# A change to a kernel

A Trainium2 kernel in Tile. Each change is traced through the code before it is run; then its result is given, and at the end why.

## The inputs

From the reference program:

~~~python
kernel_name = 'mk_conv_attn_hybrid_d2_conv_nhwc96_b0d37e'
~~~

The reference program's inputs, by name, type and shape:

~~~text
x: float32 [4, 64, 64, 96]
L0_conv_ln_gamma: float32 [96]
L0_conv_ln_beta: float32 [96]
L0_conv_W_in: float32 [96, 4896]
L0_conv_b_in: float32 [4896]
L0_conv_W_out: float32 [96, 96]
L0_conv_b_out: float32 [96]
L1_attn_Wqkv: float32 [96, 288]
L1_attn_bqkv: float32 [288]
L1_attn_Wff: float32 [96, 96]
L1_attn_bff: float32 [96]
L1_ffn_W1: float32 [384, 96]
L1_ffn_b1: float32 [384]
L1_ffn_W2: float32 [96, 384]
L1_ffn_b2: float32 [96]
~~~

## The kernel

This version passes the check below. Lines that stand in the diff are not repeated here, as marked.

~~~python
from contextlib import ExitStack
import concourse.bass as bass
import concourse.tile as tile
from concourse import mybir
from concourse.masks import make_identity
from concourse._compat import with_exitstack
F32 = mybir.dt.float32
F32R = mybir.dt.float32r
F16 = mybir.dt.float16
F8 = mybir.dt.float8e5
AF = mybir.ActivationFunctionType
ALU = mybir.AluOpType
AX = mybir.AxisListType
P = 128
B, H, W, C = 4, 64, 64, 96
L = H * W
S = 16
CA = C + 1
# ... lines 19 to 26 stand in the diff
D = C // HEADS
# ... lines 28 to 33 stand in the diff
    tc: tile.TileContext,
    x: bass.AP,
    ln_gamma: bass.AP,
    ln_beta: bass.AP,
    w_in: bass.AP,
    b_in: bass.AP,
    w_out: bass.AP,
    b_out: bass.AP,
    wqkv: bass.AP,
    bqkv: bass.AP,
    wff: bass.AP,
    bff: bass.AP,
    w1: bass.AP,
    b1: bass.AP,
    w2: bass.AP,
    b2: bass.AP,
    out: bass.AP,
):
    nc = tc.nc
    PSUM = bass.MemoryType.PSUM
# ... lines 54 to 72 stand in the diff
        load_x(0, i)
    ident = const.tile([P, P], F32, name="ident")
    make_identity(nc, ident)
    ones = const.tile([P, P], F32, name="ones")
    nc.gpsimd.memset(ones, 1.0)
    mhalf = const.tile([P, G], F32, name="mhalf")
    nc.gpsimd.memset(mhalf, -0.5)
    fold = const.tile([P, 32], F32, name="fold")
# ... lines 81 to 90 stand in the diff
        out=hmask, in_=hmask, compare_op=ALU.is_ge, fill=0.0, base=0,
        pattern=[[-D, HEADS], [0, D]], channel_multiplier=1,
    )
    nc.gpsimd.affine_select(
        out=hmask, in_=hmask, compare_op=ALU.is_ge, fill=0.0, base=D - 1,
        pattern=[[D, HEADS], [0, D]], channel_multiplier=-1,
    )
    gam = const.tile([C, 1], F32, name="gam")
    nc.scalar.dma_start(gam, ln_gamma.unsqueeze(1))
    bet = const.tile([C, 1], F32, name="bet")
    nc.scalar.dma_start(bet, ln_beta.unsqueeze(1))
    prologue = ExitStack()
    stage = prologue.enter_context(tc.tile_pool(name="stage", bufs=1))
    def split_weights(dst, src, lo_engine):
        nc.scalar.copy(dst[0:C, 0], src)
        lo_engine.tensor_tensor(dst[0:C, 1], src, dst[0:C, 0].bitcast(F32), ALU.subtract)
        v = dst.bitcast(F32)
        nc.sync.dma_start(v[C:P, 0], v[64:C, 0])
# ... lines 109 to 114 stand in the diff
        nc.scalar.dma_start(b_dug[:, k : k + 1], b_in[k * C : (k + 1) * C].unsqueeze(1))
# ... lines 116 to 123 stand in the diff
        row = stage.tile([1, C * S], F32, tag="row", name=f"row_{c0}")
        nc.scalar.dma_start(row, b_in[c0 : c0 + C * S].unsqueeze(0))
        rowp = stage.tile([1, NCG, S, 32], F32, tag="rowp", name=f"rowp_{c0}")
        nc.gpsimd.tensor_copy(rowp, row.rearrange("k (g c s) -> k g s c", g=NCG, s=S))
        per_cg = []
        for cg in range(NCG):
            t = const.tile([P, 3, NSH * P], F32R, tag=f"w{k}{cg}", name=f"w{k}{cg}")
            src = raw[:, cg * 32 * S : (cg + 1) * 32 * S].rearrange("k (c s) -> k s c", s=S)
            split_weights(
                t.rearrange("k n (s c) -> k n s c", s=S), src, nc.vector if cg % 2 else nc.gpsimd
            )
# ... lines 135 to 146 stand in the diff
    nc.scalar.dma_start(w_o[C:CA, :], b_out.unsqueeze(0))
    w_qkv = const.tile([CA, 3 * C], F32, name="w_qkv")
    nc.scalar.dma_start(w_qkv[0:C, :], wqkv)
    nc.scalar.dma_start(w_qkv[C:CA, :], bqkv.unsqueeze(0))
    w_ff = const.tile([C, C], F32, name="w_ff")
    nc.scalar.dma_start(w_ff, wff)
# ... lines 153 to 159 stand in the diff
    nc.scalar.dma_start(kvff[C:CA, :], bff.unsqueeze(0))
    w1_q = const.tile([C, HID], F8, name="w1_q")
    w2_q = const.tile([P, NK, C], F8, name="w2_q")
    b1_q = const.tile([P, NK], F32, name="b1_q")
    b2_q = const.tile([P, C], F32, name="b2_q")
    w1_sb = stage.tile([P, NK, C], F32, name="w1_sb")
# ... lines 166 to 173 stand in the diff
    nc.vector.tensor_copy(w1_q, w1_ps, saturate=False)
# ... lines 175 to 181 stand in the diff
    nc.vector.tensor_copy(b1_q, b1_8)
    b2_sb = stage.tile([P, C], F32, name="b2_sb")
    nc.scalar.dma_start(b2_sb, b2.partition_broadcast(P))
    b2_8 = stage.tile([P, C], F8, name="b2_8")
    nc.vector.tensor_copy(b2_8, b2_sb, saturate=False)
# ... lines 187 to 471 stand in the diff
    "L1_ffn_b1", "L1_ffn_W2", "L1_ffn_b2",
]
_OUTS = [((B, H, W, C), "float32")]
def kernel(**inputs):
    import numpy as _np
    import concourse.bacc as _bacc
    import concourse.tile as _tile
    from concourse import mybir as _mybir
    from concourse.bass_utils import run_bass_kernel_spmd as _run
    nc = _bacc.Bacc("TRN2", target_bir_lowering=False, num_devices=1)
    arrays, args = {}, []
    for name in _INS:
        a = _np.ascontiguousarray(inputs[name])
        arrays[f"in_{name}_dram"] = a
        args.append(nc.dram_tensor(f"in_{name}_dram", a.shape, _mybir.dt.from_np(a.dtype), kind="ExternalInput").ap())
    for i, (shape, dtype) in enumerate(_OUTS):
        dt = _mybir.dt.from_np(_np.dtype(dtype))
        args.append(nc.dram_tensor(f"out_{i}_dram", shape, dt, kind="ExternalOutput").ap())
    with _tile.TileContext(nc) as tc:
        conv_attn_hybrid_kernel(tc, *args)
    r = _run(nc, [arrays], core_ids=[0])
    got = tuple(r.results[0][f"out_{i}_dram"] for i in range(len(_OUTS)))
    return got[0]
~~~

## The check

Each version is built for the chip and then run in the instruction-level simulator with its race detector on. The run must end, and the outputs must be finite and agree with the reference within bounds. A version can fail by a data race, a semaphore race, a deadlock, NaN or inf, wrong values, a read of memory that it has not written, or a refusal by the build. The simulator fills memory that was never written with NaN and refuses most reads of bytes that still belong to an earlier tile. Tile gives a tile its slot at its first write; tiles of one tag take their slots in the order in which the code first writes them, while other ready work may be reordered; a deadlock over slots is found when the kernel is built. The race detector takes semaphore waits and drains, with what follows from them, as order. Queue order serves between TensorE's matmuls and transposes, except in the row-tile case below; on another engine it does not order a compute instruction's write after an earlier compute instruction's read, whatever the distance. It also counts as data races, when nothing orders them, two engines on one PSUM bank and 32-partition quadrant, reads included; two matmuls from different row tiles of one tiling mode into one bank and quadrant; and two Pool instructions in which different Q7 cores both read or both write the same 16 partitions, the cores being counted from each operand's start partition. A wait on an engine's compute instruction covers its earlier compute instructions. Most reads of SBUF or PSUM bytes last written under another tensor's name are refused, padding included.

## Change 1, to the kernel above

~~~diff
--- before.py
+++ after.py
@@ -19,8 +19,10 @@
 J = 4
 TC = P * J
 NCH = L // TC
+N = B * NCH
 NCG = C // 32
 NSH = S // 4
+NT = NCG * NSH
 G = 32
 GR = C // G
 HEADS = 6
@@ -28,6 +30,10 @@
 HID = 4 * C
 NK = HID // P
 A0, B0, C0 = 3 * C, 3 * C + C * S, 3 * C + 2 * C * S
+FRONT = -22
+GN0, GN_EVERY = 22, 6
+FFN0 = 15
+DRAIN_EVERY = 2
 @with_exitstack
 def conv_attn_hybrid_kernel(
     ctx: ExitStack,
@@ -54,19 +60,19 @@
     const = ctx.enter_context(tc.tile_pool(name="const", bufs=1))
     big = ctx.enter_context(tc.tile_pool(name="big", bufs=2))
     small = ctx.enter_context(tc.tile_pool(name="small", bufs=4))
-    pab = ctx.enter_context(tc.tile_pool(name="pab", bufs=3, space=PSUM))
-    pc = ctx.enter_context(tc.tile_pool(name="pc", bufs=2, space=PSUM))
-    pm = ctx.enter_context(tc.tile_pool(name="pm", bufs=2, space=PSUM))
-    pg = ctx.enter_context(tc.tile_pool(name="pg", bufs=1, space=PSUM))
+    psum = ctx.enter_context(tc.tile_pool(name="psum", bufs=1, space=PSUM))
+    BANKS = {"A": 2, "B": 1, "C": 1, "Y": 1, "M": 2, "G": 1}
+    def bank(tag, shape, name):
+        return psum.tile(shape, F32, tag=tag, name=name, bufs=BANKS[tag])
     x_v = x.rearrange("b h w c -> b (h w c)").rearrange(
-        "b (i p j c) -> b i p j c", i=NCH, p=P, j=J
+        "b (i j p c) -> b i p j c", i=NCH, p=P, j=J
     )
     out_v = out.rearrange("b h w c -> b (h w c)").rearrange(
-        "b (i p j c) -> b i p j c", i=NCH, p=P, j=J
+        "b (i j p c) -> b i p j c", i=NCH, p=P, j=J
     )
     xt = {}
     def load_x(b, i):
-        t = big.tile([P, J, C], F32, tag="x", name=f"x_{b}_{i}", bufs=2 * NCH + 2)
+        t = big.tile([P, J, C], F32, tag="x", name=f"x_{b}_{i}", bufs=2 * NCH + 5)
         nc.sync.dma_start(t, x_v[b, i])
         xt[b, i] = t
     for i in range(NCH):
@@ -81,10 +87,6 @@
     nc.gpsimd.tensor_tensor(fold, ident[:, 0:32], ident[:, 32:64], ALU.add)
     nc.gpsimd.tensor_tensor(fold, fold, ident[:, 64:96], ALU.add)
     nc.gpsimd.tensor_tensor(fold, fold, ident[:, 96:128], ALU.add)
-    sel = const.tile([P, NCG, C], F32, name="sel")
-    nc.gpsimd.memset(sel, 0.0)
-    for cg in range(NCG):
-        nc.gpsimd.tensor_copy(sel[:, cg, cg * 32 : (cg + 1) * 32], fold)
     hmask = const.tile([C, HEADS, D], F32, name="hmask")
     nc.gpsimd.memset(hmask, D ** -0.5)
     nc.gpsimd.affine_select(
@@ -109,6 +111,22 @@
         nc.sync.dma_start(v[C:P, 1], v[64:C, 1])
         nc.sync.dma_start(v[0:64, 2], v[0:64, 0])
         nc.sync.dma_start(v[64:P, 2], v[0:64, 1])
+    def split_rows(xs, xl, lo):
+        nc.sync.dma_start(xl[0:64, :].bitcast(F32), lo[0:64, :].bitcast(F32))
+        nc.sync.dma_start(xl[64:P, :].bitcast(F32), lo[0:64, :].bitcast(F32))
+        nc.sync.dma_start(xs[C:P, :].bitcast(F32), lo[64:C, :].bitcast(F32))
+    def project(ps, wt, split):
+        xs, xl = split
+        for n, mv in enumerate((xs, xs, xl)):
+            nc.tensor.matmul(ps, lhsT=wt[:, n], rhs=mv, start=(n == 0), stop=(n == 2))
+    bets = stage.tile([P, 2], F32R, name="bets")
+    betl = stage.tile([P, 2], F32R, name="betl")
+    betlo = stage.tile([C, 2], F32R, name="betlo")
+    nc.scalar.copy(bets[0:C, :], bet.to_broadcast([C, 2]))
+    nc.vector.tensor_tensor(
+        betlo, bet.to_broadcast([C, 2]), bets[0:C, :].bitcast(F32), ALU.subtract
+    )
+    split_rows(bets, betl, betlo)
     w_dug = const.tile([P, 3, 3 * C], F32R, name="w_dug")
     b_dug = const.tile([C, 3], F32, name="b_dug")
     for k in range(3):
@@ -116,8 +134,13 @@
     raw = stage.tile([C, A0], F32, name="raw0")
     nc.scalar.dma_start(raw, w_in[:, 0:A0])
     split_weights(w_dug, raw, nc.vector)
+    bias_ps = bank("M", [P, 3, NCG, NSH, 2], "bias_ps")
+    dug_ps = bank("Y", [C, 3, 2], "dug_ps")
+    for k in range(3):
+        project(dug_ps[:, k], w_dug[:, :, k * C : (k + 1) * C], (bets, betl))
+    nc.vector.tensor_tensor(b_dug, b_dug, dug_ps[:, :, 0], ALU.add)
     w_bac, b_bac = [], const.tile([P, 3, NCG, NSH], F32, name="b_bac")
-    bias_ps = pm.tile([P, 3, NCG, NSH], F32, tag="pm", name="bias_ps")
+    brow_ps = bank("C", [P, 3, NCG, NSH], "brow_ps")
     for k, c0 in enumerate((B0, A0, C0)):
         raw = stage.tile([C, C * S], F32, name=f"raw_{c0}")
         nc.scalar.dma_start(raw, w_in[:, c0 : c0 + C * S])
@@ -135,12 +158,14 @@
             per_cg.append(t)
             for sh in range(NSH):
                 nc.tensor.matmul(
-                    bias_ps[:, k, cg, sh : sh + 1],
+                    brow_ps[:, k, cg, sh : sh + 1],
                     lhsT=rowp[:, cg, sh * 4 : (sh + 1) * 4, :].rearrange("k s c -> k (s c)"),
                     rhs=ones[0:1, 0:1], start=True, stop=True,
                 )
+                project(bias_ps[:, k, cg, sh], t[:, :, sh * P : (sh + 1) * P], (bets, betl))
         w_bac.append(per_cg)
-    nc.vector.tensor_copy(b_bac, bias_ps)
+    nc.vector.tensor_copy(b_bac, brow_ps)
+    nc.vector.tensor_tensor(b_bac, b_bac, bias_ps[:, :, :, :, 0], ALU.add)
     w_b, w_a, w_c = w_bac
     w_o = const.tile([CA, C], F32, name="w_o")
     nc.scalar.dma_start(w_o[0:C, :], w_out)
@@ -153,7 +178,7 @@
     w_qt = const.tile([CA, CA], F32, name="w_qt")
     nc.gpsimd.memset(w_qt[C:CA, :], 0.0)
     nc.gpsimd.memset(w_qt[C:CA, C:CA], 1.0)
-    t_ps = pm.tile([C, CA], F32, tag="pm", name="wq_ps")
+    t_ps = bank("A", [C, CA], "wq_ps")
     nc.tensor.transpose(t_ps, w_qkv[:, 0:C], ident[:CA, :CA])
     nc.vector.tensor_copy(w_qt[0:C, :], t_ps)
     kvff = const.tile([CA, C], F32, name="kvff")
@@ -166,8 +191,8 @@
     nc.scalar.dma_start(w1_sb, w1.rearrange("(m p) k -> p m k", p=P))
     w2_sb = stage.tile([C, HID], F32, name="w2_sb")
     nc.scalar.dma_start(w2_sb, w2)
-    w1_ps = pm.tile([C, HID], F32, tag="pm", name="w1_ps")
-    w2_ps = pm.tile([P, NK, C], F32, tag="pm", name="w2_ps")
+    w1_ps = bank("A", [C, HID], "w1_ps")
+    w2_ps = bank("B", [P, NK, C], "w2_ps")
     for m in range(NK):
         nc.tensor.transpose(w1_ps[:, m * P : (m + 1) * P], w1_sb[:, m, :], ident)
         nc.tensor.transpose(w2_ps[:, m, :], w2_sb[:, m * P : (m + 1) * P], ident[:C, :C])
@@ -175,7 +200,7 @@
     nc.vector.tensor_copy(w2_q, w2_ps, saturate=False)
     b1_sb = stage.tile([NK, P], F32, name="b1_sb")
     nc.scalar.dma_start(b1_sb, b1.rearrange("(m p) -> m p", p=P))
-    b1_ps = pm.tile([P, NK], F32, tag="pm", name="b1_ps")
+    b1_ps = bank("A", [P, NK], "b1_ps")
     nc.tensor.transpose(b1_ps, b1_sb, ident[:NK, :NK])
     b1_8 = stage.tile([P, NK], F8, name="b1_8")
     nc.vector.tensor_copy(b1_8, b1_ps, saturate=False)
@@ -187,285 +212,472 @@
     nc.vector.tensor_copy(b2_q, b2_8)
     prologue.close()
     work = ctx.enter_context(tc.tile_pool(name="work", bufs=2))
-    yg_t, xa_t = [], []
+    yg = const.tile([CA, TC], F32, name="yg")
+    nc.gpsimd.memset(yg[C:CA, :], 1.0)
+    xa_t = []
     for r in range(2):
-        t = const.tile([CA, TC], F32, tag=f"yg{r}", name=f"yg{r}")
-        nc.gpsimd.memset(t[C:CA, :], 1.0)
-        yg_t.append(t)
         t = const.tile([P, J, CA], F32, tag=f"xa{r}", name=f"xa{r}")
         nc.gpsimd.memset(t[:, :, C:CA], 1.0)
         xa_t.append(t)
+    acc = bank("G", [P, 512], "acc")
+    gram_ps = acc[0:CA, 0:CA]
+    gs_ps = acc[0:1, 128:512]
+    gq_ps = acc[32:33, 128:512]
+    nc.vector.memset(acc, 0.0)
     def rsqrt(dst, var, eps):
         nc.gpsimd.tensor_scalar(dst, var, eps, None, ALU.add)
         nc.gpsimd.tensor_tensor(dst, dst, mhalf[:, : dst.shape[1]], ALU.pow)
-    def layer_norm(dst, src, eps, nm):
-        st = small.tile([P, J, 6], F32, tag="st", name=f"st_{nm}")
-        mv = small.tile([P, J, 2], F32, tag="mv", name=f"mv_{nm}")
-        for j in range(J):
-            nc.vector.bn_stats(st[:, j, :], src[:, j, :])
-        for j in range(J):
-            nc.vector.bn_aggr(mv[:, j, :], st[:, j, :])
-        rstd = small.tile([P, J], F32, tag="rstd", name=f"rstd_{nm}")
-        rsqrt(rstd, mv[:, :, 1], eps)
-        for j in range(J):
-            nc.vector.tensor_scalar(
-                dst[:, j, 0:C], src[:, j, :], mv[:, j, 0:1], rstd[:, j : j + 1],
-                ALU.subtract, ALU.mult,
-            )
+    class LayerNorm:
+        def __init__(self, eps, nm):
+            self.eps, self.nm = eps, nm
+        def stats(self, src):
+            st = small.tile([P, J, 6], F32, tag="st", name=f"st_{self.nm}")
+            self.mv = small.tile([P, J, 2], F32, tag="mv", name=f"mv_{self.nm}")
+            for j in range(J):
+                nc.vector.bn_stats(st[:, j, :], src[:, j, :])
+            for j in range(J):
+                nc.vector.bn_aggr(self.mv[:, j, :], st[:, j, :])
+        def rstd(self):
+            self.r = small.tile([P, J], F32, tag="rstd", name=f"rstd_{self.nm}")
+            rsqrt(self.r, self.mv[:, :, 1], self.eps)
+        def apply(self, dst, src):
+            nmr = small.tile([P, J], F32, tag="nmr", name=f"nmr_{self.nm}")
+            nc.vector.scalar_tensor_tensor(
+                nmr, self.mv[:, :, 0], -1.0, self.r, ALU.mult, ALU.mult
+            )
+            for j in range(J):
+                nc.scalar.activation(
+                    dst[:, j, 0:C], src[:, j, :], AF.Identity,
+                    bias=nmr[:, j : j + 1], scale=self.r[:, j : j + 1],
+                )
+        def apply_vector(self, dst, src):
+            for j in range(J):
+                nc.vector.tensor_scalar(
+                    dst[:, j, 0:C], src[:, j, :], self.mv[:, j, 0:1], self.r[:, j : j + 1],
+                    ALU.subtract, ALU.mult,
+                )
     gnm, gnr = {}, {}
     inv_n = 1.0 / (L * GR)
+    def by_group(t):
+        return t.unsqueeze(1).unsqueeze(3).to_broadcast([P, J, G, GR])
+    def grouped(t):
+        return t.rearrange("p j (g r) -> p j g r", r=GR)
     def group_sum(ps, dst):
         nc.vector.tensor_reduce(
             dst, ps.rearrange("p (j g r) -> p g j r", j=J, g=G), AX.XY, ALU.add
         )
-    def gn_mean(b):
-        ps = pm.tile([P, J * C], F32, tag="pm", name=f"gns_{b}")
+    def flat(t):
+        return t.rearrange("p j c -> p (j c)")
+    def gn_first():
+        b = 0
+        ps = bank("M", [P, J * C], "gns")
         for i in range(NCH):
             nc.tensor.matmul(
-                ps, lhsT=ones, rhs=xt[b, i].rearrange("p j c -> p (j c)"),
-                start=(i == 0), stop=(i == NCH - 1),
-            )
-        m = small.tile([P, G], F32, tag="gnm", name=f"gnm_{b}", bufs=2)
+                ps, lhsT=ones, rhs=flat(xt[b, i]), start=(i == 0), stop=(i == NCH - 1)
+            )
+        m = small.tile([P, G], F32, tag="gnm", name="gnm_0", bufs=2)
         group_sum(ps, m)
         nc.vector.tensor_scalar_mul(m, m, inv_n)
         gnm[b] = m
-    def gn_var(b):
-        ps = pm.tile([P, J * C], F32, tag="pm", name=f"gnq_{b}")
+        ps = bank("M", [P, J * C], "gnq")
         for i in range(NCH):
-            t = big.tile([P, J, C], F32, tag="gn", name=f"gv_{b}_{i}")
-            nc.gpsimd.tensor_tensor(
-                t.rearrange("p j (g r) -> p j g r", r=GR),
-                xt[b, i].rearrange("p j (g r) -> p j g r", r=GR),
-                gnm[b].unsqueeze(1).unsqueeze(3).to_broadcast([P, J, G, GR]),
-                ALU.subtract,
-            )
+            t = work.tile([P, J, C], F32, tag="xc", name=f"xc_{b}_{i}", bufs=1)
+            nc.gpsimd.tensor_tensor(grouped(t), grouped(xt[b, i]), by_group(m), ALU.subtract)
             sq = work.tile([P, J * C], F32, tag="sq", name=f"sq_{b}_{i}", bufs=1)
-            nc.scalar.activation(sq, t.rearrange("p j c -> p (j c)"), AF.Square)
+            nc.scalar.activation(sq, flat(t), AF.Square)
             nc.tensor.matmul(ps, lhsT=ones, rhs=sq, start=(i == 0), stop=(i == NCH - 1))
-        v = small.tile([P, G], F32, tag="gnv", name=f"gnv_{b}", bufs=2)
+        v = small.tile([P, G], F32, tag="gnv", name="gnv_0", bufs=2)
         group_sum(ps, v)
         nc.vector.tensor_scalar_mul(v, v, inv_n)
-        r = small.tile([P, G], F32, tag="gnr", name=f"gnr_{b}", bufs=2)
+        r = small.tile([P, G], F32, tag="gnr", name="gnr_0", bufs=2)
         rsqrt(r, v, 1e-5)
         gnr[b] = r
-    def conv_front(b, i):
-        t = big.tile([P, J, C], F32, tag="gn", name=f"gn_{b}_{i}")
-        nc.gpsimd.tensor_tensor(
-            t.rearrange("p j (g r) -> p j g r", r=GR),
-            xt[b, i].rearrange("p j (g r) -> p j g r", r=GR),
-            gnm[b].unsqueeze(1).unsqueeze(3).to_broadcast([P, J, G, GR]),
-            ALU.subtract,
-        )
-        nc.gpsimd.tensor_tensor(
-            t.rearrange("p j (g r) -> p j g r", r=GR),
-            t.rearrange("p j (g r) -> p j g r", r=GR),
-            gnr[b].unsqueeze(1).unsqueeze(3).to_broadcast([P, J, G, GR]),
-            ALU.mult,
-        )
-        layer_norm(t, t, 1e-3, f"c_{b}_{i}")
-        ps = pm.tile([C, J, P], F32, tag="pm", name=f"xnt_ps_{b}_{i}")
-        for j in range(J):
-            nc.tensor.transpose(ps[:, j, :], t[:, j, :], ident)
-        xn = work.tile([C, TC], F32, tag="xn", name=f"xn_{b}_{i}", bufs=1)
-        nc.scalar.activation(
-            xn.rearrange("c (p j) -> c j p", j=J), ps, AF.Identity, bias=bet, scale=gam
-        )
-        xs = work.tile([P, TC], F32R, tag="xs", name=f"xs_{b}_{i}")
-        lo = work.tile([C, TC], F32R, tag="lo", name=f"lo_{b}_{i}", bufs=1)
-        xl = work.tile([P, TC], F32R, tag="xl", name=f"xl_{b}_{i}")
-        nc.scalar.copy(xs[0:C, :], xn)
-        nc.vector.tensor_tensor(lo, xn, xs[0:C, :].bitcast(F32), ALU.subtract)
-        nc.sync.dma_start(xl[0:64, :].bitcast(F32), lo[0:64, :].bitcast(F32))
-        nc.sync.dma_start(xl[64:P, :].bitcast(F32), lo[0:64, :].bitcast(F32))
-        nc.sync.dma_start(xs[C:P, :].bitcast(F32), lo[64:C, :].bitcast(F32))
-        split[b, i] = xs, xl
-    split, rep = {}, {}
-    gate, ysum, state = {}, {}, {}
-    def project(pool, tag, nm, b, i, wt, m):
-        xs, xl = split[b, i]
-        ps = pool.tile([m, TC], F32, tag=tag, name=f"{nm}_{b}_{i}")
-        for n, mv in enumerate((xs, xs, xl)):
-            nc.tensor.matmul(ps, lhsT=wt[:, n], rhs=mv, start=(n == 0), stop=(n == 2))
-        return ps
-    def conv_gate(b, i):
-        d_ps = project(pab, "pab", "dps", b, i, w_dug[:, :, 2 * C :], C)
-        d = work.tile([C, TC], F32, tag="d", name=f"d_{b}_{i}", bufs=1)
-        nc.scalar.activation(d, d_ps, AF.Identity, bias=b_dug[:, 2:3])
-        u_ps = project(pab, "pab", "ups", b, i, w_dug[:, :, 0:C], C)
-        du = work.tile([C, TC], F32, tag="du", name=f"du_{b}_{i}", bufs=1)
-        nc.vector.scalar_tensor_tensor(du, u_ps, b_dug[:, 0:1], d, ALU.add, ALU.mult)
-        ps = project(pab, "pab", "gps", b, i, w_dug[:, :, C : 2 * C], C)
-        g = work.tile([C, TC], F32, tag="gate", name=f"gate_{b}_{i}")
-        nc.scalar.activation(g, ps, AF.Sigmoid, bias=b_dug[:, 1:2])
-        gate[b, i] = g
-        for cg in range(NCG):
-            for nm, src in (("d4", d), ("du4", du)):
-                t = work.tile([P, TC], F32, tag=nm, name=f"{nm}_{b}_{i}_{cg}", bufs=4)
-                for s in range(4):
-                    nc.sync.dma_start(t[s * 32 : (s + 1) * 32, :], src[cg * 32 : (cg + 1) * 32, :])
-                rep[nm, b, i, cg] = t
-    def conv_main(b, i, cg):
-        nm = f"{b}_{i}_{cg}"
-        d4, du4 = rep.pop(("d4", b, i, cg)), rep.pop(("du4", b, i, cg))
-        def proj(pool, wt, sh, n, tag):
-            return project(pool, tag, f"{n}{sh}_{cg}", b, i, wt[cg][:, :, sh * P : (sh + 1) * P], P)
-        bu = []
-        for sh in range(NSH):
-            b_ps = proj(pab, w_b, sh, "bps", "pab")
-            t = work.tile([P, TC], F32, tag="bu", name=f"bu{sh}_{nm}", bufs=4)
-            nc.scalar.activation(t, b_ps, AF.Identity, bias=b_bac[:, 0, cg, sh : sh + 1])
-            nc.gpsimd.tensor_tensor(t, t, du4, ALU.mult)
-            bu.append(t)
-        st = state.get((b, cg))
-        st_new = small.tile([P, NSH], F32, tag=f"state{cg}", name=f"state_{nm}", bufs=2)
-        ys = work.tile([P, TC], F32, tag="ys", name=f"ys_{nm}", bufs=4)
-        ch = []
-        for sh in range(NSH):
-            a_ps = proj(pab, w_a, sh, "aps", "pab")
-            da = work.tile([P, TC], F32, tag="da", name=f"da{sh}_{nm}")
+    steps = {}
+    def at(step, fn, *args):
+        steps.setdefault(step, []).append((fn, args))
+    def group_norm(b, s0):
+        v = {}
+        def first():
+            v["c_ps"] = bank("M", [P, J * C], f"gnc_ps_{b}")
+            nc.tensor.matmul(v["c_ps"], lhsT=ones, rhs=flat(xt[b, 0]), start=True, stop=True)
+        def centre():
+            v["c"] = small.tile([P, G], F32, tag="gnc", name=f"gnc_{b}", bufs=2)
+            group_sum(v["c_ps"], v["c"])
+            nc.vector.tensor_scalar_mul(v["c"], v["c"], 1.0 / (TC * GR))
+            nc.vector.memset(acc[0:33, 128:512], 0.0)
+        def sub(n):
+            t = work.tile([P, J, C], F32, tag="xc", name=f"xc_{b}_{n}", bufs=1)
+            nc.gpsimd.tensor_tensor(grouped(t), grouped(xt[b, n]), by_group(v["c"]), ALU.subtract)
+            v["t"] = t
+        def square(n):
+            sq = work.tile([P, J * C], F32, tag="sq", name=f"sq_{b}_{n}", bufs=1)
+            nc.scalar.activation(sq, flat(v["t"]), AF.Square)
+            v["sq"] = sq
+        def sums(n):
+            last = n == NCH - 1
+            nc.tensor.matmul(
+                gs_ps, lhsT=ones[:, 0:1], rhs=flat(v["t"]), start=False, stop=last,
+                skip_group_check=True,
+            )
+            nc.tensor.matmul(
+                gq_ps, lhsT=ones[:, 0:1], rhs=v["sq"], start=False, stop=last,
+                skip_group_check=True,
+            )
+        def reduce():
+            t = small.tile([33, G], F32, tag="gsq", name=f"gsq_{b}", bufs=2)
+            group_sum(gs_ps, t[0:1, :])
+            group_sum(gq_ps, t[32:33, :])
+            v["s"] = t
+        def spread():
+            v["m_ps"] = bank("M", [P, 2, G], f"gnm_ps_{b}")
+            for k in range(2):
+                r = slice(32 * k, 32 * k + 1)
+                nc.tensor.matmul(
+                    v["m_ps"][:, k, :], lhsT=ones[r, :], rhs=v["s"][r, :], start=True, stop=True
+                )
+        def moments():
+            m = small.tile([P, G], F32, tag="gnm", name=f"gnm_{b}", bufs=2)
+            w = small.tile([P, G], F32, tag="gnv", name=f"gnv_{b}", bufs=2)
+            dm = small.tile([P, G], F32, tag="gnd", name=f"gnd_{b}", bufs=2)
+            nc.vector.tensor_scalar_mul(dm, v["m_ps"][:, 0, :], inv_n)
+            nc.vector.tensor_tensor(m, dm, v["c"], ALU.add)
+            nc.vector.tensor_tensor(dm, dm, dm, ALU.mult)
             nc.vector.scalar_tensor_tensor(
-                da, a_ps, b_bac[:, 1, cg, sh : sh + 1], d4, ALU.add, ALU.mult
-            )
-            h = work.tile([P, TC], F32, tag="h", name=f"h{sh}_{nm}", bufs=3)
+                w, v["m_ps"][:, 1, :], inv_n, dm, ALU.mult, ALU.subtract
+            )
+            gnm[b], v["w"] = m, w
+        def root():
+            gnr[b] = small.tile([P, G], F32, tag="gnr", name=f"gnr_{b}", bufs=2)
+            rsqrt(gnr[b], v["w"], 1e-5)
+        at(s0 + GN0 - 6, first)
+        at(s0 + GN0 - 5, centre)
+        for n in range(NCH):
+            at(s0 + GN0 + GN_EVERY * n - 8, load_x, b, n)
+            at(s0 + GN0 + GN_EVERY * n, sub, n)
+            at(s0 + GN0 + GN_EVERY * n + 1, square, n)
+            at(s0 + GN0 + GN_EVERY * n + 2, sums, n)
+        e = s0 + GN0 + GN_EVERY * (NCH - 1) + 3
+        at(e, reduce)
+        at(e + 1, spread)
+        at(e + 2, moments)
+        at(e + 3, root)
+    split, rep, gate = {}, {}, {}
+    def front(b, i, s0):
+        nm = f"{b}_{i}"
+        v, ln = {}, LayerNorm(1e-3, f"c_{nm}")
+        def centre():
+            v["t"] = big.tile([P, J, C], F32, tag="z", name=f"z_{nm}")
+            nc.gpsimd.tensor_tensor(
+                grouped(v["t"]), grouped(xt[b, i]), by_group(gnm[b]), ALU.subtract
+            )
+        def scale():
+            nc.gpsimd.tensor_tensor(
+                grouped(v["t"]), grouped(v["t"]), by_group(gnr[b]), ALU.mult
+            )
+        def transpose():
+            v["ps"] = bank("M", [C, TC], f"xnt_ps_{nm}")
+            for j in range(J):
+                nc.tensor.transpose(v["ps"][:, j * P : (j + 1) * P], v["t"][:, j, :], ident)
+        def high():
+            v["xs"] = work.tile([P, TC], F32R, tag="xs", name=f"xs_{nm}")
+            nc.scalar.activation(v["xs"][0:C, :], v["ps"], AF.Copy, scale=gam)
+        def low():
+            lo = work.tile([C, TC], F32R, tag="lo", name=f"lo_{nm}", bufs=1)
+            v["xl"] = work.tile([P, TC], F32R, tag="xl", name=f"xl_{nm}")
+            nc.vector.scalar_tensor_tensor(
+                lo, v["ps"], gam, v["xs"][0:C, :].bitcast(F32), ALU.mult, ALU.subtract
+            )
+            split_rows(v["xs"], v["xl"], lo)
+            split[b, i] = v["xs"], v["xl"]
+        def copies(tag, src):
+            for cg in range(NCG):
+                t = work.tile([P, TC], F32, tag=tag, name=f"{tag}_{nm}_{cg}", bufs=5)
+                for q in range(4):
+                    nc.sync.dma_start(t[q * 32 : (q + 1) * 32, :], src[cg * 32 : (cg + 1) * 32, :])
+                rep[tag, b, i, cg] = t
+        def proj(k):
+            ps = v["ps"] = bank("M", [C, TC], f"dug{k}_ps_{nm}")
+            project(ps, w_dug[:, :, k * C : (k + 1) * C], split[b, i])
+        def d_out():
+            v["d"] = work.tile([C, TC], F32, tag="d", name=f"d_{nm}", bufs=1)
+            nc.scalar.activation(v["d"], v["ps"], AF.Identity, bias=b_dug[:, 2:3])
+            copies("d4", v["d"])
+        def du_out():
+            du = work.tile([C, TC], F32, tag="du", name=f"du_{nm}", bufs=1)
+            nc.vector.scalar_tensor_tensor(
+                du, v["ps"], b_dug[:, 0:1], v["d"], ALU.add, ALU.mult
+            )
+            copies("du4", du)
+        def gate_out():
+            gate[b, i] = work.tile([C, TC], F32, tag="gate", name=f"gate_{nm}")
+            nc.scalar.activation(gate[b, i], v["ps"], AF.Sigmoid, bias=b_dug[:, 1:2])
+        s = s0 + FRONT
+        at(s, centre)
+        at(s + 1, scale)
+        at(s + 5, lambda: ln.stats(v["t"]))
+        at(s + 6, ln.rstd)
+        at(s + 7, lambda: ln.apply(v["t"], v["t"]))
+        at(s + 10, transpose)
+        at(s + 11, high)
+        at(s + 11, low)
+        at(s + 14, proj, 2)
+        at(s + 15, d_out)
+        at(s + 15, proj, 0)
+        at(s + 16, du_out)
+        at(s + 16, proj, 1)
+        at(s + 17, gate_out)
+    state = {}
+    class Tile:
+        def __init__(self, k):
+            self.g, r = divmod(k, NT)
+            self.sh, self.cg = divmod(r, NCG)
+            self.b, self.i = divmod(self.g, NCH)
+            self.nm = f"{self.b}_{self.i}_{self.sh}_{self.cg}"
+            self.cols = slice(self.sh * P, (self.sh + 1) * P)
+        def proj(self, tag, wt):
+            ps = bank(tag, [P, TC], f"{tag}ps_{self.nm}")
+            project(ps, wt[self.cg][:, :, self.cols], split[self.b, self.i])
+            return ps
+        def bias(self, k):
+            return b_bac[:, k, self.cg, self.sh : self.sh + 1]
+        def b_proj(self):
+            self.b_ps = self.proj("B", w_b)
+        def b_copy(self):
+            self.bu = work.tile([P, TC], F32, tag="bu", name=f"bu_{self.nm}", bufs=4)
+            nc.scalar.activation(self.bu, self.b_ps, AF.Identity, bias=self.bias(0))
+        def b_mul(self):
+            nc.gpsimd.tensor_tensor(
+                self.bu, self.bu, rep["du4", self.b, self.i, self.cg], ALU.mult
+            )
+        def a_proj(self):
+            self.a_ps = self.proj("A", w_a)
+        def a_mul(self):
+            nc.vector.scalar_tensor_tensor(
+                self.a_ps, self.a_ps, self.bias(1), rep["d4", self.b, self.i, self.cg],
+                ALU.add, ALU.mult,
+            )
+        def scan(self):
+            self.h = work.tile([P, TC], F32, tag="h", name=f"h_{self.nm}", bufs=3)
             nc.vector.tensor_tensor_scan(
-                h, da, bu[sh], 0.0 if st is None else st[:, sh : sh + 1], ALU.mult, ALU.add
-            )
-            if i < NCH - 1:
-                nc.scalar.copy(st_new[:, sh : sh + 1], h[:, TC - 1 : TC])
-            c_ps = proj(pc, w_c, sh, "cps", "pc")
-            t = work.tile([P, TC], F32, tag="ch", name=f"ch{sh}_{nm}", bufs=3)
+                self.h, self.a_ps, self.bu,
+                0.0 if self.i == 0 else state[self.sh, self.cg], ALU.mult, ALU.add,
+            )
+        def keep(self):
+            if self.i < NCH - 1:
+                st = small.tile(
+                    [P, 1], F32, tag=f"state{self.sh}{self.cg}", name=f"state_{self.nm}", bufs=2
+                )
+                nc.scalar.copy(st, self.h[:, TC - 1 : TC])
+                state[self.sh, self.cg] = st
+        def c_proj(self):
+            self.c_ps = self.proj("C", w_c)
+        def c_mul(self):
+            self.ch = work.tile([P, TC], F32, tag="ch", name=f"ch_{self.nm}", bufs=6)
             nc.vector.scalar_tensor_tensor(
-                t, c_ps, b_bac[:, 2, cg, sh : sh + 1], h, ALU.add, ALU.mult
-            )
-            ch.append(t)
-            if sh:
-                nc.gpsimd.tensor_tensor(ys, ch[0] if sh == 1 else ys, t, ALU.add)
-        state[b, cg] = st_new
-        ysum[b, i, cg] = ys
-    gram, xat = {}, {}
-    def conv_tail(b, i):
-        y_ps = pm.tile([C, TC], F32, tag="pm", name=f"y_ps_{b}_{i}")
+                self.ch, self.c_ps, self.bias(2), self.h, ALU.add, ALU.mult
+            )
+    tiles = {}
+    y_ps = {}
+    def state_sum(b, i, sh):
+        g = b * NCH + i
+        if sh == 0:
+            y_ps[g] = bank("Y", [C, TC], f"y_ps_{b}_{i}")
         for cg in range(NCG):
             nc.tensor.matmul(
-                y_ps, lhsT=sel[:, cg, :], rhs=ysum.pop((b, i, cg)),
-                start=(cg == 0), stop=(cg == NCG - 1),
-            )
-        yg = yg_t[(b * NCH + i) % 2]
-        nc.vector.tensor_tensor(yg[0:C, :], y_ps, gate.pop((b, i)), ALU.mult)
-        yg_v = yg.rearrange("c (p j) -> c j p", j=J)
-        o_ps = pm.tile([P, J, C], F32, tag="pm", name=f"o_ps_{b}_{i}")
-        for j in range(J):
-            nc.tensor.matmul(o_ps[:, j, :], lhsT=yg_v[:, j, :], rhs=w_o, start=True, stop=True)
+                y_ps[g][cg * 32 : (cg + 1) * 32, :], lhsT=fold,
+                rhs=tiles.pop(g * NT + NCG * sh + cg).ch,
+                start=(sh == 0), stop=(sh == NSH - 1),
+                tile_position=(0, 32 * cg), skip_group_check=True,
+            )
+    xat = {}
+    def tail(b, i, s0):
+        nm = f"{b}_{i}"
+        v, ln = {}, LayerNorm(1e-5, f"a_{nm}")
+        t, xa = xt[b, i], xa_t[i % 2]
+        def gated():
+            nc.vector.tensor_tensor(
+                yg[0:C, :], y_ps.pop(b * NCH + i), gate.pop((b, i)), ALU.mult
+            )
+        def project_out():
+            ps = v["ps"] = bank("M", [P, J, C], f"o_ps_{nm}")
+            for j in range(J):
+                nc.tensor.matmul(
+                    ps[:, j, :], lhsT=yg[:, j * P : (j + 1) * P], rhs=w_o, start=True, stop=True
+                )
+        def residual():
+            nc.vector.tensor_tensor(t, v["ps"], t, ALU.add)
+        def gram():
+            ps = v["ps"] = bank("M", [CA, J, P], f"xat_ps_{nm}")
+            for j in range(J):
+                nc.tensor.transpose(ps[:, j, :], xa[:, j, :], ident)
+            for j in range(J):
+                nc.tensor.matmul(
+                    gram_ps, lhsT=xa[:, j, :], rhs=xa[:, j, :], start=False,
+                    stop=(i == NCH - 1 and j == J - 1), skip_group_check=True,
+                )
+        def keep():
+            xat[b, i] = big.tile([CA, J, P], F32, tag="xat", name=f"xat_{nm}", bufs=NCH + 2)
+            nc.scalar.copy(xat[b, i], v["ps"])
+        at(s0 + 1, gated)
+        at(s0 + 2, project_out)
+        at(s0 + 3, residual)
+        at(s0 + 4, lambda: ln.stats(t))
+        at(s0 + 5, ln.rstd)
+        at(s0 + 6, lambda: ln.apply(xa, t))
+        at(s0 + 7, gram)
+        at(s0 + 8, keep)
+    rmat = {}
+    def attn_matrix(b, s0):
+        v = {}
+        def gram_out():
+            v["g"] = work.tile([CA, CA], F32, tag="g_sb", name=f"g_sb_{b}", bufs=1)
+            nc.vector.tensor_copy(v["g"], gram_ps)
+            nc.vector.memset(gram_ps, 0.0)
+        def mm(shape, nm, lhsT, rhs):
+            v["ps"] = bank("M", shape, f"{nm}_ps_{b}")
+            nc.tensor.matmul(v["ps"], lhsT=lhsT, rhs=rhs, start=True, stop=True)
+        def gk():
+            mm([CA, C], "gk", v["g"], w_qkv[:, C : 2 * C])
+            v["gk"] = work.tile([CA, C], F32, tag="gk", name=f"gk_{b}", bufs=1)
+            nc.vector.tensor_copy(v["gk"], v["ps"])
+        def kv():
+            mm([C, C], "kv", w_qkv[:, 2 * C : 3 * C], v["gk"])
+            v["kv"] = work.tile([C, C], F32, tag="kv", name=f"kv_{b}", bufs=1)
+            nc.vector.tensor_tensor(
+                v["kv"], v["ps"], hmask.rearrange("p h d -> p (h d)"), ALU.mult
+            )
+        def ff():
+            mm([C, C], "f", v["kv"], w_ff)
+            nc.vector.tensor_copy(kvff[0:C, :], v["ps"])
+        def r():
+            mm([CA, C], "r", w_qt, kvff)
+            rmat[b] = work.tile([CA, C], F32, tag="rmat", name=f"rmat_{b}")
+            nc.vector.tensor_copy(rmat[b], v["ps"])
+        for n, fn in enumerate((gram_out, gk, kv, ff, r)):
+            at(s0 + 8 + n, fn)
+    def ffn(b, i, s0, drain):
+        nm = f"{b}_{i}"
+        v, ln = {}, LayerNorm(1e-5, f"f_{nm}")
         t = xt[b, i]
-        nc.vector.tensor_tensor(t, o_ps, t, ALU.add)
-        xa = xa_t[(b * NCH + i) % 2]
-        layer_norm(xa, t, 1e-5, f"a_{b}_{i}")
-        if i == 0:
-            gram[b] = pg.tile([CA, CA], F32, tag="gram", name=f"gram_{b}")
-        for j in range(J):
+        def attention():
+            ps = v["ps"] = bank("A" if drain else "M", [P, J, C], f"a_ps_{nm}")
+            xa = xat.pop((b, i))
+            for j in range(J):
+                nc.tensor.matmul(
+                    ps[:, j, :], lhsT=xa[:, j, :], rhs=rmat[b], start=True, stop=True
+                )
+        def residual():
+            nc.vector.tensor_tensor(t, v["ps"], t, ALU.add)
+        def apply():
+            v["xn"] = work.tile([P, J, C], F32, tag="xn2", name=f"xn2_{nm}", bufs=1)
+            (ln.apply_vector if drain else ln.apply)(v["xn"], t)
+        def transpose():
+            ps = bank("B" if drain else "M", [C, TC], f"xq_ps_{nm}")
+            for j in range(J):
+                nc.tensor.transpose(ps[:, j * P : (j + 1) * P], v["xn"][:, j, :], ident)
+            v["xq"] = work.tile([C, TC], F8, tag="xq", name=f"xq_{nm}")
+            nc.scalar.activation(v["xq"], ps, AF.Copy, saturate=False)
+        def hidden(m):
+            v["h", m] = bank(("C", "Y", "M")[m] if drain else "M", [P, TC], f"h_ps{m}_{nm}")
             nc.tensor.matmul(
-                gram[b], lhsT=xa[:, j, :], rhs=xa[:, j, :],
-                start=(i == 0 and j == 0), stop=(i == NCH - 1 and j == J - 1),
-            )
-        ps = pm.tile([CA, J, P], F32, tag="pm", name=f"xat_ps_{b}_{i}")
-        for j in range(J):
-            nc.tensor.transpose(ps[:, j, :], xa[:, j, :], ident)
-        xt_ = big.tile([CA, J, P], F32, tag="xat", name=f"xat_{b}_{i}", bufs=NCH + 1)
-        nc.scalar.copy(xt_, ps)
-        xat[b, i] = xt_
-    rmat = {}
-    def attn_matrix(b):
-        g_sb = work.tile([CA, CA], F32, tag="g_sb", name=f"g_sb_{b}", bufs=1)
-        nc.vector.tensor_copy(g_sb, gram.pop(b))
-        t_ps = pm.tile([CA, C], F32, tag="pm", name=f"gk_ps_{b}")
-        nc.tensor.matmul(t_ps, lhsT=g_sb, rhs=w_qkv[:, C : 2 * C], start=True, stop=True)
-        gk = work.tile([CA, C], F32, tag="gk", name=f"gk_{b}", bufs=1)
-        nc.vector.tensor_copy(gk, t_ps)
-        kv_ps = pm.tile([C, C], F32, tag="pm", name=f"kv_ps_{b}")
-        nc.tensor.matmul(kv_ps, lhsT=w_qkv[:, 2 * C : 3 * C], rhs=gk, start=True, stop=True)
-        kv = work.tile([C, C], F32, tag="kv", name=f"kv_{b}", bufs=1)
-        nc.vector.tensor_tensor(kv, kv_ps, hmask.rearrange("p h d -> p (h d)"), ALU.mult)
-        f_ps = pm.tile([C, C], F32, tag="pm", name=f"f_ps_{b}")
-        nc.tensor.matmul(f_ps, lhsT=kv, rhs=w_ff, start=True, stop=True)
-        nc.vector.tensor_copy(kvff[0:C, :], f_ps)
-        r_ps = pm.tile([CA, C], F32, tag="pm", name=f"r_ps_{b}")
-        nc.tensor.matmul(r_ps, lhsT=w_qt, rhs=kvff, start=True, stop=True)
-        r = work.tile([CA, C], F32, tag="rmat", name=f"rmat_{b}")
-        nc.vector.tensor_copy(r, r_ps)
-        rmat[b] = r
-    def attn_ffn(b, i):
-        nm = f"{b}_{i}"
-        t = xt.pop((b, i))
-        xa = xat.pop((b, i))
-        a_ps = pm.tile([P, J, C], F32, tag="pm", name=f"a_ps_{nm}")
-        for j in range(J):
-            nc.tensor.matmul(a_ps[:, j, :], lhsT=xa[:, j, :], rhs=rmat[b], start=True, stop=True)
-        nc.vector.tensor_tensor(t, a_ps, t, ALU.add)
-        xn = work.tile([P, J, C], F32, tag="xn2", name=f"xn2_{nm}", bufs=1)
-        layer_norm(xn, t, 1e-5, f"f_{nm}")
-        ps = pm.tile([C, J, P], F32, tag="pm", name=f"xq_ps_{nm}")
-        for j in range(J):
-            nc.tensor.transpose(ps[:, j, :], xn[:, j, :], ident)
-        xq = work.tile([C, J * P], F8, tag="xq", name=f"xq_{nm}")
-        nc.scalar.activation(xq, ps.rearrange("c j p -> c (j p)"), AF.Copy, saturate=False)
-        hr = work.tile([P, NK, TC], F16, tag="hr", name=f"hr_{nm}", bufs=1)
+                v["h", m], lhsT=w1_q[:, m * P : (m + 1) * P], rhs=v["xq"], start=True, stop=True
+            )
+        def relu(m):
+            if m == 0:
+                v["hq"] = work.tile([P, NK, TC], F8, tag="hq", name=f"hq_{nm}", bufs=1)
+            h16 = work.tile([P, TC], F16, tag="h16", name=f"h16_{m}_{nm}")
+            nc.scalar.copy(h16, v["h", m])
+            hr = work.tile([P, TC], F16, tag="hr", name=f"hr_{m}_{nm}")
+            nc.gpsimd.tensor_scalar(
+                hr, h16, b1_q[:, m : m + 1], 0.0, ALU.add, ALU.max
+            )
+            v["hr", m] = hr
+        def quant(m):
+            nc.scalar.activation(v["hq"][:, m, :], v["hr", m], AF.Copy, saturate=False)
+        def project_out():
+            ps = v["ps"] = bank("M", [P, J, C], f"y2_ps_{nm}")
+            for j in range(J):
+                for m in range(NK):
+                    nc.tensor.matmul(
+                        ps[:, j, :], lhsT=v["hq"][:, m, j * P : (j + 1) * P], rhs=w2_q[:, m, :],
+                        start=(m == 0), stop=(m == NK - 1),
+                    )
+        def round_out():
+            v["y16"] = work.tile([P, J, C], F16, tag="y16", name=f"y16_{nm}", bufs=1)
+            nc.scalar.copy(v["y16"], v["ps"])
+        def bias_out():
+            v["yb"] = work.tile([P, J, C], F16, tag="yb", name=f"yb_{nm}", bufs=1)
+            nc.gpsimd.tensor_tensor(
+                v["yb"], v["y16"], b2_q.unsqueeze(1).to_broadcast([P, J, C]), ALU.add
+            )
+        def store():
+            o = work.tile([P, J, C], F32, tag="o", name=f"o_{nm}", bufs=1)
+            nc.gpsimd.tensor_tensor(o, t, v["yb"], ALU.add)
+            nc.sync.dma_start(out_v[b, i], o)
+        at(s0, attention)
+        at(s0 + 1, residual)
+        at(s0 + 2, lambda: ln.stats(t))
+        at(s0 + 3, ln.rstd)
+        at(s0 + 4, apply)
+        at(s0 + 5, transpose)
         for m in range(NK):
-            h_ps = pm.tile([P, TC], F32, tag="pm", name=f"h_ps{m}_{nm}")
-            nc.tensor.matmul(
-                h_ps, lhsT=w1_q[:, m * P : (m + 1) * P], rhs=xq, start=True, stop=True
-            )
-            h16 = work.tile([P, TC], F16, tag="h16", name=f"h16_{m}_{nm}")
-            nc.scalar.copy(h16, h_ps)
-            nc.vector.tensor_scalar(
-                hr[:, m, :], h16, b1_q[:, m : m + 1], 0.0, ALU.add, ALU.max
-            )
-        hq = work.tile([P, NK, TC], F8, tag="hq", name=f"hq_{nm}", bufs=1)
-        nc.scalar.activation(hq, hr, AF.Copy, saturate=False)
-        y_ps = pm.tile([P, J, C], F32, tag="pm", name=f"y2_ps_{nm}")
-        for j in range(J):
-            for m in range(NK):
-                nc.tensor.matmul(
-                    y_ps[:, j, :], lhsT=hq[:, m, j * P : (j + 1) * P], rhs=w2_q[:, m, :],
-                    start=(m == 0), stop=(m == NK - 1),
-                )
-        y16 = work.tile([P, J, C], F16, tag="y16", name=f"y16_{nm}", bufs=1)
-        nc.scalar.copy(y16, y_ps)
-        yb = work.tile([P, J, C], F16, tag="yb", name=f"yb_{nm}", bufs=1)
-        nc.vector.tensor_tensor(
-            yb, y16, b2_q.unsqueeze(1).to_broadcast([P, J, C]), ALU.add
-        )
-        o = work.tile([P, J, C], F32, tag="o", name=f"o_{nm}", bufs=1)
-        nc.gpsimd.tensor_tensor(o, t, yb, ALU.add)
-        nc.sync.dma_start(out_v[b, i], o)
-    gn_mean(0)
-    gn_var(0)
-    conv_front(0, 0)
-    conv_gate(0, 0)
-    N = B * NCH
-    for g in range(N + NCH):
-        b, i = divmod(g, NCH)
-        if g < N:
-            conv_main(b, i, 0)
-        if 1 <= g <= N:
-            conv_tail(*divmod(g - 1, NCH))
-            if i == 0:
-                attn_matrix(b - 1)
-        if b + 1 < B and i == NCH - 2:
-            gn_mean(b + 1)
-        if g < N:
-            conv_main(b, i, 1)
-        if b >= 1:
-            attn_ffn(b - 1, i)
+            at(s0 + 6 + m, hidden, m)
+            at(s0 + 7 + m, relu, m)
+            at(s0 + 8 + m, quant, m)
+        at(s0 + 11, project_out)
+        at(s0 + 12, round_out)
+        at(s0 + 13, bias_out)
+        at(s0 + 14, store)
+    gn_first()
+    K = N * NT
+    for b in range(B):
+        for i in range(NCH):
+            s0 = (b * NCH + i) * NT
+            front(b, i, s0)
+            for sh in range(NSH):
+                at(s0 + NCG * (sh + 1), state_sum, b, i, sh)
+            at(s0 + NT, tail, b, i, s0 + NT)
+            if b < B - 1:
+                at(s0 + NCH * NT + FFN0, ffn, b, i, s0 + NCH * NT + FFN0, False)
+            else:
+                e = K + FFN0 + DRAIN_EVERY * i
+                at(e, ffn, b, i, e, True)
         if b + 1 < B:
-            for n in range(0 if i == 0 else i + 2, min(i + 3, NCH)):
-                load_x(b + 1, n)
-            if i == NCH - 2:
-                gn_var(b + 1)
-        if g + 1 < N:
-            conv_front(*divmod(g + 1, NCH))
-            conv_gate(*divmod(g + 1, NCH))
-        if g < N:
-            conv_main(b, i, 2)
+            group_norm(b + 1, b * NCH * NT)
+        at((b + 1) * NCH * NT, attn_matrix, b, (b + 1) * NCH * NT)
+    def call(step):
+        todo = steps.get(step, [])
+        n = 0
+        while n < len(todo):
+            fn, args = todo[n]
+            fn(*args)
+            n += 1
+    with tc.manual_schedule():
+        s = FRONT
+        while s < K or any(q >= s for q in steps):
+            for k in (s, s + 1, s + 2):
+                if 0 <= k < K and k not in tiles:
+                    tiles[k] = Tile(k)
+            if 0 <= s + 1 < K:
+                tiles[s + 1].a_proj()
+            if 0 <= s < K:
+                tiles[s].c_proj()
+            if 0 < s <= K:
+                last.keep()
+            if 0 <= s + 1 < K:
+                tiles[s + 1].b_mul()
+            if 0 <= s < K:
+                last = tiles[s]
+                last.scan()
+            if 0 <= s + 1 < K:
+                tiles[s + 1].a_mul()
+            if 0 <= s < K:
+                last.c_mul()
+            call(s)
+            if 0 <= s + 2 < K:
+                tiles[s + 2].b_proj()
+                tiles[s + 2].b_copy()
+            s += 1
 _INS = [
     "x", "L0_conv_ln_gamma", "L0_conv_ln_beta", "L0_conv_W_in", "L0_conv_b_in", "L0_conv_W_out",
     "L0_conv_b_out", "L1_attn_Wqkv", "L1_attn_bqkv", "L1_attn_Wff", "L1_attn_bff", "L1_ffn_W1",
~~~

### Trace

1. Hunks in order.
 - Constants: `N`, `NT = NCG * NSH`, `FRONT`, `GN0`, `FFN0`, `DRAIN_EVERY`.
 - Pools: one PSUM pool with tags A, B, C, Y, M, G. `x_v`/`out_v` are reordered. Tag x has `2 * NCH + 5` buffers.
 - `sel` is removed.
 - `split_rows`, `project` and the beta tiles are added. Beta goes through `bias_ps`, `dug_ps` and `brow_ps`.
 - Prologue PSUM tags are renamed.
 - The body is rewritten: `acc` (bank G), LayerNorm on ScalarE, `group_norm`, `front`, `Tile`, `state_sum`, `tail`, `attn_matrix`, `ffn`, and a step table under `tc.manual_schedule()`.

2. Constants by hand: NCH = 4096/512 = 8, N = 32, NCG = 3, NSH = 4, NT = 12, K = 384, CA = 97, NK = 3. PSUM banks: 2+1+1+1+2+1 = 8, exactly the eight of the core. `[P, J, C]` is 1536 bytes and `[P, TC]` is 2048, so each fits one bank.

3. SBUF space, in bytes.
 - const: nine weight tiles 55296, w_dug 3456, yg 2048, two xa 3136, the rest about 5728; about 69664.
 - small: about 3072.
 - big: x 21*1536 = 32256, z 3072, xat 10*2048 = 20480; 55808.
 - work: xc+sq 3072, xs+lo+xl 10240, d4+du4 20480, d+du 4096, gate 4096, bu 8192, h 6144, ch 12288, attention pieces 1952, ffn pieces 11264; 81824.
 - The sum is about 210368 against about 212,800 (about 208 KiB). It fits by about 2.4 KB.

4. Token order. `(i j p c)` makes token j*128+p. The transposes write columns `j * P : (j + 1) * P`, so the scan runs in token order, and `yg[:, j * P : (j + 1) * P]` goes back the same way. Input and output views agree.

5. Beta moved into the bias. `high` gives gam*z and `low` gives gam*z minus that high part. The projection of beta is added to `b_dug` and `b_bac`. The split form matches `project`: rows 0:96 high, C:P holds the low part's rows 64:96, and `xl` holds low rows 0:64 twice. `bets` and `betl` are filled on all 128 partitions before use. In `bias_ps` each group closes before the next one's `start`, in code order, so cleared bits do no harm in that order.

6. Does tag M (two slots) ever have three holders? Steps modulo 12: front transpose 0, read 1; proj 4/5/6, read 5/6/7; tail output 2, read 3; gram transposes 7, read 8; ffn attention 3, read 4; hidden 9/10/11, read 10/11/0; y2 2, read 3; group norm first 4, read 5, and spread 8, read 9. At step 3 the older ffn's `round_out` is registered before the next `attention`, so one slot is free. At step 5 `d_out` precedes `proj, 0`. At step 10 `relu` 0 is registered before `hidden` 1. Two slots suffice.

7. Other slots. `x`: load (b+1, 7) at b*96+56 needs the store of (b-1, 2) at b*96+53, which is earlier. `xs` for group g is written at s0-11, and group g-2's last `c_proj` is at s0-13. `ch` has at most about four live of six. Y is read at s0+1 by `gated` before the next `state_sum` at s0+3.

8. `d4`, five buffers. Group g writes three at s0-22+15 = s0-7. Group g-1 still reads cg 0 at tile r = 9, whose `a_mul` runs at step s0-4. Six are live in code order, with five slots. Is this a cycle? The third tile's DMA sits on the SP queue and waits for a VectorE read at s0-4. Up to there VectorE runs `a_mul`, `scan`, `c_mul` and `du_out`, which need only tiles already present. What queues behind on SP (du4 copies, ffn's output store, an x load) is first needed at s0-1 or later. Per engine no cycle exists. If the manual schedule demanded a free slot in global code order, the build would refuse it; the printed lines do not decide that. It remains a possible fault.

9. Bank G. Every matmul into `acc` uses `start=False`, after `nc.vector.memset(acc, 0.0)`. The Trainium skill's PSUM page allows zero plus no `first_mm` on trn2: add or overwrite give the same. `memset(gram_ps, 0.0)` and `memset(acc[0:33, 128:512], 0.0)` reset disjoint columns, each before its next group. `gram` of the last i is at +7 and `gram_out` at +8. `gs_ps` and `gq_ps` both contract 128 rows and write quadrants 0 and 1, so they share a row tile. VectorE against TensorE here is serialised by bank. Closed.

10. `state_sum` writes partitions 32*cg with `tile_position=(0, 32 * cg)`: one row tile, three column tiles, disjoint quadrants. `start` clears only its own quadrant. Closed.

11. `spread`: `r = slice(32 * k, 32 * k + 1)`, then `nc.tensor.matmul(v["m_ps"][:, k, :], lhsT=ones[r, :], rhs=v["s"][r, :], start=True, stop=True)`. For k = 0 the operands start at partition 0 with one row. For k = 1 they start at partition 32 with one row. The TensorE page takes the row tile from the operands' start partition, so these are row tiles 0 and 32, each with K = 1 and M = 128, the same shape and so one tiling mode. Both outputs are in `m_ps`, a `[P, 2, G]` fp32 tile of 256 bytes per partition: one bank, all four quadrants. Does anything separate them? They are adjacent on TensorE. Both read `v["s"]`, whose two VectorE reductions come earlier. The second waits for nothing the first produces; their columns 0:32 and 32:64 are disjoint. The queue gives program order, but across two row tiles of one tiling mode in one bank and quadrant it does not serve. The PSUM page reports two writes from different row tiles into one bank and quadrant as a collision. This happens at step 68 of batch 0, and again for batches 2 and 3.

12. Remaining operands. `a_mul` and `scan` take one PSUM input each. `gpsimd` in `relu` reads `h16` in SBUF. `gsq` rows 1 to 31 are never read. `apply` passes `[P, 1]` bias and scale in SBUF. In the drain, tags A, B, C and Y are idle after step K+1, and the first ffn starts at K+15.

13. Weighing. The two adjacent row-tile writes of step 11 lie in one bank and quadrants with no wait between, on every schedule that keeps code order. The five-slot `d4` question would come earlier, at the build, but rests on unseen builder behaviour and has no per-engine cycle. The forecast is a data race in `spread`.

Verdict before the run: it fails with a data race (chance of passing: 24 in 100).

### Result

The version failed with a data race.

~~~text
PsumBankConflict: PSUM bank conflict (core 0): PE WRITE(gnm_ps_1_2941) and the earlier PE WRITE(gnm_ps_1_2941) both use PSUM bank 1, partitions 0-31, and nothing orders them: the earlier instruction is PE instruction #1039 and engine PE is only synchronized with PE instructions through #1021. PSUM collision: two Tensor Engine matmuls from different row tiles (stationary operands at SBUF partitions 0 and 32, tiling mode 32x128) write the same PSUM bank quadrant (partitions 0-127 and 0-127) without ordering. The PE array runs different row tiles of one tiling mode concurrently; on trn2 this is NRT error 1004 (PSUM_COLLISION) at 4 or more fp32 columns per matmul and silently wrong sums at 1-2 columns.
Prior Instruction I-2942 :  PE Matmult wait:S[Activation_49]>=236 out=[dt.float32@gnm_ps_1_2941_set:[[64, 128], [1, 32]]] in=[dt.float32@gsq_1_2904_set:[[32, 1], [1, 32]], dt.float32@ones_88_set:[[128, 1], [1, 128]]] start_tensor_calc=True stop_tensor_calc=True tile_size=(32, 128) tile_position=(0, 0) 
Current Instruction I-2943 :  PE Matmult out=[dt.float32@gnm_ps_1_2941_set+32:[[64, 128], [1, 32]]] in=[dt.float32@gsq_1_2904_set+1024:[[32, 1], [1, 32]], dt.float32@ones_88_set+4096:[[128, 1], [1, 128]]] start_tensor_calc=True stop_tensor_calc=True tile_size=(32, 128) tile_position=(32, 0) 
~~~

## Trying a fix

Step 11 found this: I-2942 and I-2943 are the two `spread` matmuls, with stationary rows at partitions 0 and 32, writing `gnm_ps_1` in bank 1 without order. This repair supplies one row tile; a second tile of tag M could exceed its two slots.

~~~diff
--- before.py
+++ after.py
@@ -325,15 +325,14 @@
             )
         def reduce():
-            t = small.tile([33, G], F32, tag="gsq", name=f"gsq_{b}", bufs=2)
-            group_sum(gs_ps, t[0:1, :])
-            group_sum(gq_ps, t[32:33, :])
+            t = small.tile([33, 2, G], F32, tag="gsq", name=f"gsq_{b}", bufs=2)
+            nc.vector.memset(t, 0.0)
+            group_sum(gs_ps, t[0:1, 0, :])
+            group_sum(gq_ps, t[32:33, 1, :])
             v["s"] = t
         def spread():
             v["m_ps"] = bank("M", [P, 2, G], f"gnm_ps_{b}")
-            for k in range(2):
-                r = slice(32 * k, 32 * k + 1)
-                nc.tensor.matmul(
-                    v["m_ps"][:, k, :], lhsT=ones[r, :], rhs=v["s"][r, :], start=True, stop=True
-                )
+            nc.tensor.matmul(
+                flat(v["m_ps"]), lhsT=ones[0:33, :], rhs=flat(v["s"]), start=True, stop=True
+            )
         def moments():
             m = small.tile([P, G], F32, tag="gnm", name=f"gnm_{b}", bufs=2)
~~~

One matmul over 33 rows replaces the pair, so no second row tile exists. Zeros outside row 0 of the first half and row 32 of the second keep the two sums apart. `gsq` grows by 128 bytes in each of two buffers, within the roughly 2.4 KB estimated in step 3. The run stopped in the first batch, so a fault in the attention, ffn or drain steps may still be hidden. A pass is likelier than not. Chance of passing: 77 in 100.

The patched version passed the check.

The run confirms that one matmul over rows 0 to 32 closes the conflict and that no further fault stops the check; the patched version was not run on a chip. This is a cure: the second row tile and the second write are gone, and both sums still reach `moments`. It gives up the overlap of the two small matmuls and adds a `memset`. No other printed place needs mending.

## Why change 1 failed

The rule comes from the Trainium skill's PSUM page and from the message: two TensorE writes from different row tiles of one tiling mode into one bank and quadrant need ordering beyond queue order. Before the change the group norm sums used `lhsT=ones` over all 128 rows, so they had a single row tile.

A chip would be harmed: the message and the PSUM page give error 1004 at 4 or more fp32 columns, and each matmul here writes 32. That was not run.

The trace in hindsight. Step 11 decided it. Step 1 is false on one point: `brow_ps` carries the rows of `b_in` through `rowp`, and beta goes only through `bias_ps` and `dug_ps`. Step 6 is false where it finds never more than two holders of tag M in code order; it leaves out the ffn transpose at 8 and the `attn_matrix` uses. At step 112 `a_ps`, `dug2_ps` and `gnc_ps` are all live in code order because `residual` is appended last. At step 204 the front transpose, `h_ps2` and `r_ps` are too, because `r` is registered before `relu` 2. Step 8's question about six `d4` tiles on five slots rested on unseen builder behaviour. Its list of VectorE work before s0-4 is incomplete: LayerNorm work of `tail` and `ffn` runs there too, and it needs nothing queued behind the `d4` copies. The patched version keeps those lines and the M tag, and its SBUF total grows by only 256 bytes, so they do not stop the build or fail the check.

To carry over. When a change feeds small-K matmuls from operands at different 32-partition starts, check whether any two from different row tiles of one tiling mode write the same PSUM bank and quadrant with no wait that orders them; disjoint columns and TensorE queue order do not separate row tiles.
